# A change to a kernel

A Trainium2 kernel in Tile. Each change is traced through the code before it is run; then its result is given, and at the end why.

## The inputs

From the reference program:

~~~python
kernel_name = 'mk_metaformer_d2_conv_nchw256_4e482f'
~~~

The reference program's inputs, by name, type and shape:

~~~text
x: float32 [4, 256, 64, 64]
L0_conv_w_off: float32 [27, 256, 3, 3]
L0_conv_b_off: float32 [27]
L0_conv_w_conv: float32 [256, 256, 3, 3]
L0_ffn_U_i: float32 [256, 256]
L0_ffn_V_i: float32 [256, 256]
L0_ffn_b_i: float32 [256]
L0_ffn_U_f: float32 [256, 256]
L0_ffn_V_f: float32 [256, 256]
L0_ffn_b_f: float32 [256]
L0_ffn_U_c: float32 [256, 256]
L0_ffn_V_c: float32 [256, 256]
L0_ffn_b_c: float32 [256]
L0_ffn_U_o: float32 [256, 256]
L0_ffn_V_o: float32 [256, 256]
L0_ffn_b_o: float32 [256]
L1_conv_w: float32 [256, 3]
L1_conv_gamma: float32 [256]
L1_conv_beta: float32 [256]
L1_conv_running_mean: float32 [256]
L1_conv_running_var: float32 [256]
L1_ffn_U_i: float32 [256, 256]
L1_ffn_V_i: float32 [256, 256]
L1_ffn_b_i: float32 [256]
L1_ffn_U_f: float32 [256, 256]
L1_ffn_V_f: float32 [256, 256]
L1_ffn_b_f: float32 [256]
L1_ffn_U_c: float32 [256, 256]
L1_ffn_V_c: float32 [256, 256]
L1_ffn_b_c: float32 [256]
L1_ffn_U_o: float32 [256, 256]
L1_ffn_V_o: float32 [256, 256]
L1_ffn_b_o: float32 [256]
~~~

## The kernel

This version passes the check below. Parts that the changes do not touch are left out, as marked.

~~~python
from contextlib import ExitStack
import numpy as np
import concourse.bass as bass
import concourse.tile as tile
from concourse import bass_isa, mybir
from concourse._compat import with_exitstack
from concourse.bass import ds
from concourse.masks import make_identity
F32 = mybir.dt.float32
I32 = mybir.dt.int32
AF = mybir.ActivationFunctionType
ALU = mybir.AluOpType
AX = mybir.AxisListType
PSUM = bass.MemoryType.PSUM
DRAM = bass.MemoryType.DRAM
P = 128
B, C, H, W = 4, 256, 64, 64
T = H * W
NC = C // P
K = 9
NOM = 27
R = H // 2
# ... lines 23 to 28 stand in the diff
TOL = 2e-6
def inv_sqrt(nc, pool, v, n):
    y = pool.tile([P, n], F32, name="nwy", tag=f"nwy{n}")
    t = pool.tile([P, n], F32, name="nwt", tag=f"nwt{n}")
    nc.vector.tensor_scalar(y.bitcast(I32), v.bitcast(I32), -0.5, float(0x5F3759DF), ALU.mult, ALU.add)
# ... lines 34 to 38 left out
def row_stats(nc, pool, xs, eps, out=None):
    n = sum(x.shape[1] for x in xs)
    st = pool.tile([P, n, 6], F32, name="st", tag=f"st{n}")
    i = 0
    for x in xs:
        for j in range(x.shape[1]):
            nc.vector.bn_stats(st[:, i], x[:, j])
            i += 1
    return norm_of(nc, pool, st, eps, out)
def norm_of(nc, pool, st, eps, out=None):
# ... lines 49 to 52 left out
    low = pool.tile([P, n], F32, name="low", tag=f"low{n}")
# ... lines 54 to 57 left out
    nc.vector.scalar_tensor_tensor(v, d, C / 4.0, v, ALU.mult, ALU.add)
    nc.vector.tensor_scalar(v, v, 1.0 / C, eps, ALU.mult, ALU.add)
    rs = inv_sqrt(nc, pool, v, n)
    nc.vector.scalar_tensor_tensor(low, s, -0.5, rs, ALU.mult, ALU.mult)
    if out is not None:
        nc.vector.tensor_scalar(out[0], s, 0.5, None, ALU.mult)
        nc.vector.tensor_copy(out[1], rs)
# ... lines 65 to 78 stand in the diff
    def borders():
        zero = vp.tile([P, 2 * C], F32, name="zero", tag="vt", bufs=3)
        nc.vector.memset(zero, 0.0)
        for i in range(B):
            tab = tabs[i]
            nc.sync.dma_start(tab[0], zero[:TY])
            nc.sync.dma_start(tab[TX - 1], zero[:TY])
            nc.sync.dma_start(tab[1, :, 0:C], zero[:TY, 0:C])
            nc.sync.dma_start(tab[TX - 2, :, C:], zero[:TY, C:])
            for y in (0, 1, TY - 2, TY - 1):
# ... lines 89 to 96 stand in the diff
        xt = cm_p.tile([P, 2, NC, P], F32, name="xc", tag="cm")
# ... lines 98 to 104 stand in the diff
                    zp[:, e],
                    xt[:, e, k],
                    woff[:, k],
                    start=(e + k == 0),
                    stop=(e + k == NC),
                    skip_group_check=True,
                )
        nc.scalar.copy(z, zp)
    def offsets(c0, z, lo, hi):
        n = z.shape[2]
        todo = []
# ... lines 116 to 125 left out
        last = {t[0]: i for i, t in enumerate(todo)}
# ... lines 127 to 163 left out
        over = whole.bitcast(F32)
# ... lines 165 to 200 left out
    N = len(groups)
    tiles_of, norms = {}, {}
    def load(g, engine):
        if g < N:
            c, n = groups[g][2:]
            tiles_of[g] = [gp.tile([P, n, C], F32, name="xb", tag="square") for _ in range(2)]
            for e, x in enumerate(tiles_of[g]):
                engine.dma_start(x, x_in[:, e * W + c : e * W + c + n])
    def stats(g):
        if g < N:
            xs, n = tiles_of[g], groups[g][3]
            rs, low = row_stats(nc, sm, xs, 1e-6)
            norms[g] = [(x[:, j], rs, low, e * n + j) for j in range(n) for e, x in enumerate(xs)]
    def norm(g, n):
        for x, rs, low, j in norms[g][:n]:
# ... lines 216 to 221 left out
    nc.sync.dma_start(first, grid[1])
    borders()
    stats(0)
    stats(1)
    norm(0, 2)
    xt = turned(*(x[:, 0] for x in tiles_of[0]))
    summed, sampled, ready = None, [], []
# ... lines 229 to 235 stand in the diff
                norm(g + 1, -(-2 * groups[g + 1][3] // n))
            now = xt
            if nxt is not None:
                xt = turned(*(x[:, (j + 1) % n] for x in nxt))
            taps(z[:, :, j], now)
            if j == 0 and summed is not None:
                ready += offsets(*summed)
        summed = (c, z, lo, hi)
# ... lines 244 to 247 left out
        for o, w in sampled:
            keep(o, w)
        sampled = [(o, samples(o, om.pop(o))) for o in ready]
        ready = []
    nc.sync.dma_start(wconv, w_conv)
    for o, w in sampled:
# ... lines 254 to 342 stand in the diff
    def __call__(self, ins):
        i = ins.ins
        if i.engine in self.last:
            self.tc.add_manual_dep(
                i,
                self.last[i.engine],
# ... lines 349 to 351 left out
        self.last[i.engine] = i.name
class Ordered:
    class Engine:
        def __init__(self, engine, after):
            self.engine, self.after = engine, after
        def __getattr__(self, name):
            op = getattr(self.engine, name)
            def told(*args, **kw):
                ins = op(*args, **kw)
                self.after(ins)
                return ins
            return told
    def __init__(self, nc, after):
        self.nc = nc
        for e in ("tensor", "vector", "scalar", "gpsimd", "sync"):
            setattr(self, e, Ordered.Engine(getattr(nc, e), after))
    def __getattr__(self, name):
        return getattr(self.nc, name)
def lstm_weights(nc, pool, U, V, bias, tag="", late=lambda ins: None):
    Us = pool.tile([P, NC, 3, C], F32, name=f"Us{tag}")
    Vs = pool.tile([P, NC, 3, C], F32, name=f"Vs{tag}")
    bs = pool.tile([P, 3, NC], F32, name=f"bs{tag}")
    for g in range(3):
        late(nc.sync.dma_start(Us[:, :, g, :], U[g].rearrange("(k p) m -> p k m", p=P)))
        late(nc.sync.dma_start(Vs[:, :, g, :], V[g].rearrange("(k p) m -> p k m", p=P)))
        with nc.allow_non_contiguous_dma(reason="256 numbers"):
            late(nc.sync.dma_start(bs[:, g, :], bias[g].rearrange("(m p) -> p m", p=P)))
# ... lines 379 to 386 stand in the diff
                    nc.tensor.matmul(
                        G[g][:, m],
                        Us[:, k, g, m * P : (m + 1) * P],
                        x[:, k],
                        start=(g == gs[0] and m == 0 and k == 0),
# ... lines 392 to 399 stand in the diff
                    nc.tensor.matmul(
                        G[g][:, m],
                        Vs[:, k, g, m * P : (m + 1) * P],
                        h[:, k],
                        start=False,
                        stop=(g == gs[-1] and m == NC - 1 and k == NC - 1),
                        skip_group_check=True,
                    )
def update(nc, pool, shape, G, bs, h, cell, out):
    tg = pool.tile(shape, F32, name="tg", tag="tg")
    ti = pool.tile(shape, F32, name="ti", tag="ti")
    to = pool.tile(shape, F32, name="to", tag="to")
    hc = pool.tile(shape, F32, name="hc", tag="hc")
    th = pool.tile(shape, F32, name="th", tag="th")
    nc.vector.tensor_mul(hc, h, cell)
    for t, g, f in ((tg, 2, AF.Tanh), (ti, 0, AF.Sigmoid)):
        for m in range(NC):
            nc.scalar.activation(t[:, m], G[g][:, m], f, bias=bs[:, g, m : m + 1])
    nc.vector.tensor_mul(tg, tg, ti)
    nc.vector.tensor_add(cell, hc, tg)
    for m in range(NC):
        nc.scalar.activation(to[:, m], G[1][:, m], AF.Sigmoid, bias=bs[:, 1, m : m + 1])
    nc.scalar.activation(th, cell, AF.Tanh)
    nc.vector.tensor_mul(out, to, th)
def segments(x):
# ... lines 425 to 431 stand in the diff
def shift(nc, to, guess):
# ... lines 433 to 511 stand in the diff
        nc.vector.tensor_sub(d, end, guess)
        nc.vector.tensor_mul(d, d, d)
        ok = st.tile([P, NC, P], F32, name="ok", tag="th")
        nc.vector.tensor_scalar(
            segments(ok)[:, :, :, 0 : R - 1],
            segments(d)[:, :, :, 0 : R - 1],
            TOL * TOL,
            None,
            ALU.is_le,
            ALU.add,
            accum_out=cnt[:, i : i + 1],
        )
def gated_lstm(tc, pools, const, weights, src, dst, cnt, gate):
# ... lines 525 to 534 stand in the diff
            t0 = ORDER[b * NB]
            nc.sync.dma_start(ring[:, b % 3], src[:, t0 : t0 + NB])
    def store(b):
        t0 = ORDER[b * NB]
        nc.sync.dma_start(dst[:, t0 : t0 + NB], ring[:, b % 3])
    sts, normal, turned, cms = {}, {}, {}, {}
    def gated(b, j):
        if b >= NBATCH:
            return
# ... lines 544 to 552 stand in the diff
            normal[b] = norm_of(nc, sm, sts.pop(b), 1e-5)
    def norm(b, p):
        if b < NBATCH:
            xn = yp.tile([P, 2, C], F32, name="xn", tag="xn")
            for i in range(2):
                normalize(nc, xn[:, i], ring[:, b % 3, 2 * p + i], *normal[b], 2 * p + i)
            turned[b, p] = xn
# ... lines 560 to 566 stand in the diff
            turned[b, p] = pt
    def keep(b, p):
        if b < NBATCH:
# ... lines 570 to 576 stand in the diff
            del cms[b, j // 2]
        return G
    cell = st.tile(shape, F32, name="cell", tag="cell")
    cguess = st.tile(shape, F32, name="cguess", tag="cguess")
    hguess = st.tile(shape, F32, name="hguess", tag="hguess")
    h = st.tile(shape, F32, name="h", tag="h", bufs=3)
    hc = st.tile(shape, F32, name="hc", tag="hc")
# ... lines 584 to 595 left out
    G, c, last = project_step(0), cguess, None
    def put(b, j, out):
        ht = ps_ms.tile([P, C], F32, name="ht", tag="ms")
# ... lines 599 to 628 left out
    for n in range(N):
        b, j = divmod(n, NB)
        recur(nc, G, Vs, h)
        tg, ti, to, th = (st.tile(shape, F32, name=t, tag=t) for t in ("tg", "ti", "to", "th"))
# ... lines 633 to 646 left out
        if n + 1 < N:
            hc = st.tile(shape, F32, name="hc", tag="hc")
            nc.vector.tensor_mul(hc, h, c)
            G = project_step(n + 1)
# ... lines 651 to 657 left out
        last = (b, j, out) if n >= WARM else None
        spare(b, j)
    put(*last)
    store(last[0])
    count_held(nc, st, cnt, ((h, hguess), (cell, cguess)))
class Gate:
    def __init__(self, tc, pools, const, params):
# ... lines 665 to 671 stand in the diff
        self.sum = kp.tile([B, 2, C], F32, name="gsum", tag="gsum")
        nc.vector.memset(self.sum, 0.0)
# ... lines 674 to 701 stand in the diff
    def gates(self):
        nc = self.tc.nc
        ident = self.const[0]
        sm, ps_ms, wk, gp = (self.pools[n] for n in ("small", "misc", "median", "square"))
        ws, scale, rmean, beta = self.params
# ... lines 707 to 711 left out
        mx = wk.tile([P, C], F32, name="mx", tag="mx")
        nc.vector.tensor_max(mx, self.mx[:, 0], self.mx[:, 1])
        pm = ps_ms.tile([P, NC, P], F32, name="pm", tag="ms")
        for k in range(NC):
            nc.tensor.transpose(pm[:, k], mx[:, k * P : (k + 1) * P], ident)
# ... lines 717 to 723 stand in the diff
        me = u[:, :, :, 0]
        nc.vector.tensor_scalar(me, pq[:, 0].rearrange("p k i -> p i k"), 1.0 / T, None, ALU.mult)
        va = wk.tile([P, B * NC], F32, name="va", tag="va")
        va3 = va.rearrange("p (i k) -> p i k", i=B)
        nc.vector.scalar_tensor_tensor(va3, me, float(T), me, ALU.mult, ALU.mult)
        nc.vector.tensor_sub(va3, pq[:, 1].rearrange("p k i -> p i k"), va3)
        nc.vector.tensor_scalar(va, va, 1.0 / (T - 1.0), 1e-30, ALU.mult, ALU.max)
# ... lines 731 to 745 left out
        for n, place in enumerate((P * NU // 2 - 1, P * NU // 2)):
# ... lines 747 to 770 left out
        gt = wk.tile([P, B, NC], F32, name="gt", tag="gt")
        nc.scalar.activation(gt, z, AF.Sigmoid)
        G2 = wk.tile([P, NC, P], F32, name="G2", tag="G2")
        pg = ps_ms.tile([P, C], F32, name="gp", tag="ms")
        for k in range(NC):
            nc.vector.tensor_copy(
                G2[:, k].rearrange("p (i r) -> p i r", i=B), gt[:, :, k : k + 1].to_broadcast([P, B, R])
            )
# ... lines 779 to 785 stand in the diff
def channel_mean(nc, out, mean_w, x):
    for k in range(NC):
        nc.tensor.matmul(out, mean_w, x[:, k], start=(k == 0), stop=(k == NC - 1))
def over_chunks(ap):
    a = ap.unsqueeze(1)
    return a.to_broadcast([a.shape[0], NC, *a.shape[2:]])
def project_all(nc, G, Us, x):
    for g in GATES:
        for m in range(NC):
            for k in range(NC):
                nc.tensor.matmul(
# ... lines 797 to 801 left out
                    skip_group_check=True,
# ... lines 803 to 815 left out
def lstm_in_order(tc, X, const, U, V, bias):
    nc = tc.nc
    _, mean_w, _, eps5 = const
    shape = [P, NC, B]
    with ExitStack() as ctx:
        wp = ctx.enter_context(tc.tile_pool(name="ow", bufs=1))
        wk = ctx.enter_context(tc.tile_pool(name="ok", bufs=2))
        st = ctx.enter_context(tc.tile_pool(name="os", bufs=3))
        ps_g = ctx.enter_context(tc.tile_pool(name="op_g", bufs=1, space=PSUM))
        ps_s = ctx.enter_context(tc.tile_pool(name="op_s", bufs=2, space=PSUM))
        Us, Vs, bs = lstm_weights(nc, wp, U, V, bias)
        hist = wp.tile([P, NC, B, W + 1], F32, name="hist")
        cell = wp.tile(shape, F32, name="ocell")
# ... lines 829 to 835 left out
            mean = ps_s.tile([P, B, W], F32, name="mean", tag="st")
            channel_mean(nc, mean, mean_w, d)
            nc.vector.tensor_sub(d, d, over_chunks(mean))
            sq = wk.tile([P, NC, B, W], F32, name="sq", tag="sq")
# ... lines 840 to 854 left out
def channel_gate(tc, X, const, w, gamma, beta, mean, var):
    nc = tc.nc
    _, mean_w, eps6, eps5 = const
    NB = 512
    NU = NC * 3
    BIG = 3.0e38
    with ExitStack() as ctx:
        wp = ctx.enter_context(tc.tile_pool(name="gw", bufs=1))
        dram = ctx.enter_context(tc.tile_pool(name="gd", bufs=2, space=DRAM))
        yp = ctx.enter_context(tc.tile_pool(name="gy", bufs=1))
        wk = ctx.enter_context(tc.tile_pool(name="gk", bufs=2))
        ps = ctx.enter_context(tc.tile_pool(name="gp", bufs=4, space=PSUM))
# ... lines 867 to 873 left out
        scale = wp.tile([P, NC], F32, name="scale")
# ... lines 875 to 885 left out
                sq = wk.tile([P, NC, NB], F32, name="sq", tag="sq")
# ... lines 887 to 937 left out
            gate = wk.tile([P, NC], F32, name="gate", tag="gate")
# ... lines 939 to 945 left out
        cp = ctx.enter_context(tc.tile_pool(name="oc", bufs=1))
        X = cp.tile([P, NC, B, T], F32, name="X")
        ident = cp.tile([P, P], F32, name="oident")
# ... lines 949 to 955 left out
        const = (ident, mean_w, eps6, eps5)
# ... lines 957 to 988 left out
def metaformer_kernel(ctx: ExitStack, tc: tile.TileContext, a: dict, out: bass.AP):
    nc = tc.nc
    fp = ctx.enter_context(tc.tile_pool(name="flag", bufs=1))
    dr = ctx.enter_context(tc.tile_pool(name="dram", bufs=1, space=DRAM))
    cnt = fp.tile([P, 2, 2], F32, name="cnt")
    x1 = dr.tile([P, NTILE, C], F32, name="x1d")
    x2 = dr.tile([P, NTILE, C], F32, name="x2d")
    ffn = [[[a[f"L{layer}_ffn_{kind}_{g}"] for g in "ioc"] for kind in "UVb"] for layer in range(2)]
    gate = [a[f"L1_conv_{n}"] for n in ("w", "gamma", "beta", "running_mean", "running_var")]
    with ExitStack() as main:
        def pool(name, bufs, space=None):
            kw = {} if space is None else {"space": space}
            return main.enter_context(tc.tile_pool(name=name, bufs=bufs, **kw))
        cp = pool("const", 1)
        pools = {
            "chunk": pool("chunk", 2),
# ... lines 1005 to 1011 stand in the diff
            "keep": pool("keep", 1),
# ... lines 1013 to 1021 stand in the diff
        make_identity(nc, ident)
        from_above = cp.tile([P, P], F32, name="from_above")
        nc.vector.tensor_copy(from_above[:, 1:], ident[:, : P - 1])
        nc.vector.memset(from_above.rearrange("p (i r) -> p i r", i=B)[:, :, 0:1], 0.0)
        from_below = cp.tile([P, P], F32, name="from_below")
# ... lines 1027 to 1033 stand in the diff
        nc.sync.dma_start(woff, a["w_off"].rearrange("(n p) k o -> p n (k o)", p=P))
        ones = cp.tile([1, P], F32, name="ones")
        nc.vector.memset(ones, 1.0)
        brow = cp.tile([1, 2 * OC, NOM], F32, name="brow")
        nc.sync.dma_start(
            brow, a["b_off"].rearrange("(a b o) -> a b o", a=1, b=1).to_broadcast([1, 2 * OC, NOM])
        )
# ... lines 1041 to 1047 stand in the diff
        vec = []
        for name, v in zip(("gamma", "beta", "rmean", "rvar"), gate[1:]):
            t = cp.tile([P, NC], F32, name=name)
            with nc.allow_non_contiguous_dma(reason="256 numbers"):
                nc.sync.dma_start(t, v.rearrange("(k p) -> p k", p=P))
            vec.append(t)
        gamma, beta, rmean, rvar = vec
        nc.vector.tensor_scalar(rvar, rvar, 1e-5, None, ALU.add)
# ... lines 1056 to 1062 stand in the diff
    bad = fp.tile([P, 1], F32, name="bad")
    all_held = 4.0 * NC * B * (R - 1)
    nc.vector.tensor_scalar(bad, held, all_held - 0.5, None, ALU.is_lt)
    anybad = fp.tile([P, 1], F32, name="anybad")
    nc.gpsimd.partition_all_reduce(anybad, bad, P, bass_isa.ReduceOp.max)
    flag = fp.tile([P, 1], I32, name="flag")
# ... lines 1069 to 1072 left out
def sampling_grid():
    grid = np.empty((B, R, 2, OC, K, 2), np.float32)
    tap = np.arange(K)
    grid[..., 0] = np.arange(OC)[:, None] - 1 + tap // 3
    grid[..., 1] = (2 * np.arange(R)[:, None] + np.arange(2))[:, :, None, None] - 1 + tap % 3
    first = (np.repeat(np.arange(B), R)[:, None] * NENT + 2 * TY + 2) * 2 * C
# ... lines 1079 to 1108 left out
~~~

## The check

Each version is built for the chip and then run in the instruction-level simulator with its race detector on. The run must end, and the outputs must be finite and agree with the reference within bounds. A version can fail by a data race, a semaphore race, a deadlock, NaN or inf, wrong values, a read of memory that it has not written, or a refusal by the build. The simulator fills memory that was never written with NaN and refuses most reads of bytes that still belong to an earlier tile. Tile gives a tile its slot at its first write; tiles of one tag take their slots in the order in which the code first writes them, while other ready work may be reordered; a deadlock over slots is found when the kernel is built.

## Change 1, to the kernel above

~~~diff
--- before.py
+++ after.py
@@ -23,6 +23,7 @@
 NTILE = 2 * W
 OC = 8
 NB = 8
+RING = 40
 TX, TY = W + 3, H + 4
 NENT = TX * TY
 WARM = 16
@@ -65,14 +66,15 @@
     return rs, low
 def normalize(nc, out, x, rs, low, j, f=AF.Identity):
     nc.scalar.activation(out, x, f, scale=rs[:, j : j + 1], bias=low[:, j : j + 1])
-def deform_conv(tc, pools, const, wts_, x_in, table, x1):
+def prepare(tc, pools, const, wts_, x_in, table):
     after = pools["after"]
     nc = Ordered(tc.nc, after)
     ident, from_above, from_below = const
     woff, ones, brow, wconv, w_conv, grid = wts_
-    stp, gp, vp, ps_tr, ps_ac, ps_ms, ps_a, sm, xr_p, cm_p = (
-        pools[n] for n in ("chunk", "square", "v", "tr", "acc", "misc", "ga", "small", "res", "cm")
+    stp, gp, vp, ps_tr, ps_ac, ps_ms, sm, cm_p = (
+        pools[n] for n in ("chunk", "square", "v", "tr", "acc", "misc", "small", "cm")
     )
+    ring = pools["ring"].rearrange("p n c -> p (n c)")
     tabs = table.rearrange("(i x y) c -> i x y c", i=B, y=TY)
     gr = sm.tile([P, 2, OC, 2 * K], F32, name="gr", tag="gr", bufs=1)
     first = sm.tile([P, 1], F32, name="first", tag="first", bufs=1)
@@ -89,8 +91,10 @@
                 nc.sync.dma_start(tab[1 : TX - 1, y, :], zero[: TX - 2])
     plan = pools["dram"].tile([NTILE // OC, P, 5, OC, K], F32, name="plan")
     om = {}
+    count = []
     def turned(even, odd):
-        pt = ps_ms.tile([P, 2, NC, P], F32, name="pt", tag="ms")
+        pt = ps_ms.tile([P, 2, NC, P], F32, name="pt", tag=("ms", "ys")[len(count) % 2])
+        count.append(0)
         for e, x in enumerate((even, odd)):
             for k in range(NC):
                 nc.tensor.transpose(pt[:, e, k], x[:, k * P : (k + 1) * P], ident)
@@ -98,7 +102,7 @@
         nc.scalar.copy(xt, pt)
         return xt
     def taps(z, xt):
-        zp = ps_a.tile([P, 2, K * NOM], F32, name="zp", tag="ga")
+        zp = ps_ac.tile([P, 2, K * NOM], F32, name="zp", tag="acc")
         for e in range(2):
             for k in range(NC):
                 nc.tensor.matmul(
@@ -229,7 +233,7 @@
     for g, (lo, hi, c, n) in enumerate(groups):
         load(g + 3, nc.gpsimd)
         stats(g + 2)
-        z = stp.tile([P, 2, n, K * NOM], F32, name="z", tag="z")
+        z = ring[:, g % 2 * NB * C :][:, : 2 * n * K * NOM].rearrange("p (e j t) -> p e j t", e=2, j=n)
         for j in range(n):
             nxt = tiles_of[g] if j + 1 < n else tiles_of.get(g + 1)
             if g + 1 < N:
@@ -254,89 +258,7 @@
         keep(o, w)
     for o in offsets(*summed):
         keep(o, samples(o, om.pop(o)))
-    nc = tc.nc
-    tiles = [*range(NTILE - WARM, NTILE), *range(NTILE - WARM)]
-    chunk = {}
-    def plan_of(c):
-        if c not in chunk:
-            chunk[c] = stp.tile([P, 5, OC, K], F32, name=f"used{c}", tag="used", bufs=3)
-            nc.sync.dma_start(chunk[c], plan[c])
-        return chunk[c]
-    def gather(n):
-        r = {"units": [], "sq": [], "w": [], "v": []}
-        for i in range(2):
-            t, kk = divmod(2 * n + i, K)
-            r["units"].append((tiles[t], kk))
-        for i, (t, kk) in enumerate(r["units"]):
-            c, o = divmod(t, OC)
-            w = plan_of(c)
-            nxt = (2 * n + i) // K + OC
-            if nxt < NTILE:
-                plan_of(tiles[nxt] // OC)
-            sq = gp.tile([P, 4 * C], F32, name="square", tag="square")
-            after(
-                nc.gpsimd.indirect_dma_start(
-                    out=sq,
-                    out_offset=None,
-                    in_=pools["numbers"](table),
-                    in_offset=bass.IndirectOffsetOnAxis(ap=w[:, 4, o, kk : kk + 1].bitcast(I32), axis=0),
-                )
-            )
-            r["sq"].append(sq)
-            r["w"].append([w[:, q, o, kk : kk + 1] for q in range(4)])
-        return r
-    def scale(r):
-        for i in range(2):
-            v = vp.tile([P, C], F32, name="v", tag="v", bufs=6)
-            after(nc.scalar.activation(v, r["sq"][i][:, 0:C], AF.Copy, scale=r["w"][i][0]))
-            r["v"].append(v)
-    def combine(r):
-        for q in range(1, 4):
-            for v, sq, w in zip(r["v"], r["sq"], r["w"]):
-                after(
-                    nc.vector.scalar_tensor_tensor(v, sq[:, q * C : (q + 1) * C], w[q], v, ALU.mult, ALU.add)
-                )
-    def turn(r):
-        tr = ps_tr.tile([P, 2, NC, P], F32, name="tr", tag="tr")
-        for i in range(2):
-            for k in range(NC):
-                after(nc.tensor.transpose(tr[:, i, k], r["v"][i][:, k * P : (k + 1) * P], ident))
-        r["vt"] = vp.tile([P, 2, NC, P], F32, name="vt", tag="vt", bufs=3)
-        after(nc.scalar.copy(r["vt"], tr))
-    acc = {}
-    def convolve(r):
-        for i, (t, kk) in enumerate(r["units"]):
-            tp, j = divmod(t, 2)
-            if (j, kk) == (0, 0):
-                xr = xr_p.tile([P, 2, C], F32, name=f"xr{tp}", tag="xr")
-                nc.sync.dma_start(xr, x_in[:, t : t + 2])
-                acc[tp] = xr, ps_ac.tile([P, 2, C], F32, name=f"acc{tp}", tag="acc")
-            for k in range(NC):
-                after(
-                    nc.tensor.matmul(
-                        acc[tp][1][:, j],
-                        r["vt"][:, i, k],
-                        wconv[:, k, kk, :],
-                        start=((j, kk, k) == (0, 0, 0)),
-                        stop=(kk == K - 1 and k == NC - 1),
-                        skip_group_check=True,
-                    )
-                )
-            if (j, kk) == (1, K - 1):
-                xr, a = acc.pop(tp)
-                after(nc.vector.tensor_add(xr, xr, a))
-                nc.sync.dma_start(x1[:, t - 1 : t + 1], xr)
-    N = NTILE * K // 2
-    r = {}
-    for n in range(N + 2):
-        if n < N:
-            r[n] = gather(n)
-            scale(r[n])
-        if 0 <= n - 1 < N:
-            combine(r[n - 1])
-            turn(r[n - 1])
-        if n - 2 >= 0:
-            convolve(r.pop(n - 2))
+    return plan
 class InOrder:
     def __init__(self, tc):
         self.tc, self.last = tc, {}
@@ -379,8 +301,8 @@
     return Us, Vs, bs
 GATES = (2, 0, 1)
 SHARED = ((2, 0), (1,))
-def project(nc, G, Us, x):
-    for gs in SHARED:
+def project(nc, G, Us, x, shared=SHARED):
+    for gs in shared:
         for g in gs:
             for m in range(NC):
                 for k in range(NC):
@@ -392,8 +314,8 @@
                         stop=False,
                         skip_group_check=True,
                     )
-def recur(nc, G, Vs, h):
-    for gs in SHARED:
+def recur(nc, G, Vs, h, shared=SHARED):
+    for gs in shared:
         for g in gs:
             for m in range(NC):
                 for k in range(NC):
@@ -425,7 +347,8 @@
     return x.rearrange("p k (i r) -> p k i r", i=B)
 ORDER = [*range(NTILE - WARM, NTILE), *range(NTILE)]
 def gate_banks(ps_a, ps_b):
-    ga = ps_a.tile([P, 2, NC, P], F32, name="ga", tag="ga")
+    pool, tag = ps_a
+    ga = pool.tile([P, 2, NC, P], F32, name="ga", tag=tag)
     pool, tag = ps_b
     gb = pool.tile([P, NC, P], F32, name="gb", tag=tag)
     return {2: ga[:, 0], 0: ga[:, 1], 1: gb}
@@ -433,79 +356,366 @@
     to, guess = segments(to), segments(guess)
     nc.vector.memset(to[:, :, :, 0:1], 0.0)
     nc.vector.tensor_copy(to[:, :, :, 1:R], guess[:, :, :, 0 : R - 1])
-def lstm(tc, pools, const, weights, src, dst, cnt, stats):
-    nc = tc.nc
+class Spare:
+    def __init__(self):
+        self.todo = {}
+    def give(self, engine, slot, us, do, room=lambda: True):
+        self.todo.setdefault(engine, []).append((slot, us, do, room))
+    def run(self, engine, slot, us):
+        left = self.todo.get(engine, [])
+        n = 0
+        while n < len(left):
+            ready, cost, do, room = left[n]
+            if ready <= slot and room() and (cost <= us + 0.3 or slot - ready > 6):
+                del left[n]
+                us -= cost
+                do(slot)
+            else:
+                n += 1
+    def empty(self):
+        return not any(self.todo.values())
+def sample_and_recur(tc, pools, const, wconv, x_in, table, plan, x1, x2, weights, cnt, gate):
+    nc = Ordered(tc.nc, pools["after"])
     ident = const[0]
     Us, Vs, bs = weights
-    order = ORDER
-    st, cm_p, sm, ps_a, ps_ms, yp = (pools[n] for n in ("state", "cm", "small", "ga", "misc", "y"))
+    stp, gp, vp, ps_tr, ps_ac, ps_ms, ps_a, ps_b, sm, st, cm_p, yp = (
+        pools[n] for n in ("chunk", "square", "v", "tr", "acc", "misc", "ga", "gb", "small", "state", "cm", "y")
+    )
+    ring = pools["ring"]
     shape = [P, NC, P]
-    ring = pools["ring"]
-    def load(b):
-        with tc.high_priority():
-            return load_first(b)
-    def load_first(b):
-        t0 = order[b * NB]
-        x = ring[:, b % 3]
-        nc.sync.dma_start(x, src[:, t0 : t0 + NB])
-        rs, low = row_stats(nc, sm, [x], 1e-5)
-        cms = []
-        for j in range(0, NB, 2):
-            xn = yp.tile([P, 2, C], F32, name="xn", tag="xn")
-            pt = ps_ms.tile([P, 2, NC, P], F32, name="xt", tag="ms")
-            for i in range(2):
-                normalize(nc, xn[:, i], x[:, j + i], rs, low, j + i)
-                for k in range(NC):
-                    nc.tensor.transpose(pt[:, i, k], xn[:, i, k * P : (k + 1) * P], ident)
-            cm = cm_p.tile([P, 2, NC, P], F32, name="cm", tag="cm")
-            nc.scalar.copy(cm, pt)
-            cms += [cm[:, 0], cm[:, 1]]
-        return x, cms
-    cell = st.tile(shape, F32, name="cell", tag="cell")
-    cguess = st.tile(shape, F32, name="cguess", tag="cguess")
-    hguess = st.tile(shape, F32, name="hguess", tag="hguess")
-    zero = st.tile(shape, F32, name="h", tag="h", bufs=3)
-    nc.vector.memset(zero, 0.0)
-    nc.vector.memset(cguess, 0.0)
-    def gates():
-        return gate_banks(ps_a, (pools["gb"], "gb"))
-    batches = {0: load(0)}
-    G = gates()
-    project(nc, G, Us, batches[0][1][0])
-    h, c = zero, cguess
-    for n, t in enumerate(order):
+    spare = Spare()
+    give = spare.give
+    PAIRS = NTILE * K // 2
+    STEPS = len(ORDER)
+    def place(n, k=1):
+        return ring[:, n % RING : n % RING + k]
+    chunk = {}
+    def plan_of(c):
+        if c not in chunk:
+            chunk[c] = stp.tile([P, 5, OC, K], F32, name=f"used{c}", tag="used", bufs=3)
+            nc.sync.dma_start(chunk[c], plan[c])
+        return chunk[c]
+    rounds = {}
+    def gather(n):
+        r = rounds[n] = {"units": [], "sq": [], "w": [], "v": []}
+        for i in range(2):
+            q, kk = divmod(2 * n + i, K)
+            c, o = divmod(ORDER[q], OC)
+            w = plan_of(c)
+            if q + OC < NTILE:
+                plan_of(ORDER[q + OC] // OC)
+            sq = gp.tile([P, 4 * C], F32, name="square", tag="square")
+            nc.gpsimd.indirect_dma_start(
+                out=sq,
+                out_offset=None,
+                in_=pools["numbers"](table),
+                in_offset=bass.IndirectOffsetOnAxis(ap=w[:, 4, o, kk : kk + 1].bitcast(I32), axis=0),
+            )
+            r["units"].append((q, kk))
+            r["sq"].append(sq)
+            r["w"].append([w[:, j, o, kk : kk + 1] for j in range(4)])
+    def scale(n):
+        r = rounds[n]
+        for i in range(2):
+            v = vp.tile([P, C], F32, name="v", tag="v", bufs=6)
+            nc.scalar.activation(v, r["sq"][i][:, 0:C], AF.Copy, scale=r["w"][i][0])
+            r["v"].append(v)
+    def combine(n):
+        r = rounds[n]
+        for q in range(1, 4):
+            for v, sq, w in zip(r["v"], r["sq"], r["w"]):
+                nc.vector.scalar_tensor_tensor(v, sq[:, q * C : (q + 1) * C], w[q], v, ALU.mult, ALU.add)
+    def turn(n):
+        r = rounds[n]
+        r["tr"] = ps_tr.tile([P, 2, NC, P], F32, name="tr", tag="tr")
+        for i in range(2):
+            for k in range(NC):
+                nc.tensor.transpose(r["tr"][:, i, k], r["v"][i][:, k * P : (k + 1) * P], ident)
+    def copy(n):
+        r = rounds[n]
+        r["vt"] = vp.tile([P, 2, NC, P], F32, name="vt", tag="vt", bufs=3)
+        nc.scalar.copy(r["vt"], r["tr"])
+    acc = {}
+    def convolve(n, slot):
+        r = rounds.pop(n)
+        for i, (q, kk) in enumerate(r["units"]):
+            p, j = divmod(q, 2)
+            if (j, kk) == (0, 0):
+                acc[p] = ps_ac.tile([P, 2, C], F32, name=f"acc{p}", tag="acc")
+            for k in range(NC):
+                nc.tensor.matmul(
+                    acc[p][:, j],
+                    r["vt"][:, i, k],
+                    wconv[:, k, kk, :],
+                    start=((j, kk, k) == (0, 0, 0)),
+                    stop=(kk == K - 1 and k == NC - 1),
+                    skip_group_check=True,
+                )
+            if (j, kk) == (1, K - 1):
+                give("DVE", slot + 1, 0.0, lambda s, p=p: sampled(p, s))
+    through = set()
+    def fetch(p):
+        n = 2 * p
+        if n < NTILE:
+            assert n < RING or {n - RING, n - RING + 1} <= through
+            nc.sync.dma_start(place(n, 2), x_in[:, ORDER[n] : ORDER[n] + 2])
+        elif n % NB == 0:
+            assert {*range(n - RING, n - RING + NB)} <= through
+            nc.sync.dma_start(place(n, NB), x1[:, ORDER[n] : ORDER[n] + NB])
+    sts = {}
+    def stat(b):
+        if b not in sts:
+            sts[b] = sm.tile([P, 2 * NB, 6], F32, name="st", tag="stb", bufs=3)
+        return sts[b]
+    def sampled(p, slot):
+        x = place(2 * p, 2)
+        nc.vector.tensor_add(x, x, acc.pop(p))
+        nc.sync.dma_start(x1[:, ORDER[2 * p] : ORDER[2 * p] + 2], x)
+        known(p, slot)
+    def known(p, slot):
+        for n in (2 * p, 2 * p + 1):
+            give("DVE", slot, 0.42, lambda s, n=n: measured(n, s))
+    def measured(n, slot):
         b, j = divmod(n, NB)
-        if j == 0 and (b + 1) * NB < len(order):
-            batches[b + 1] = load(b + 1)
-        if n == WARM:
-            start = st.tile(shape, F32, name="h", tag="h", bufs=3)
-            shift(nc, start, hguess)
-            shift(nc, cell, cguess)
-            h, c = start, cell
-        recur(nc, G, Vs, h)
-        if n + 1 < len(order):
-            Gn = gates()
-            b1, j1 = divmod(n + 1, NB)
-            project(nc, Gn, Us, batches[b1][1][j1])
-        out = hguess if n == WARM - 1 else st.tile(shape, F32, name="h", tag="h", bufs=3)
-        with tc.high_priority():
-            update(nc, st, shape, G, bs, h, c, out)
-        if n >= WARM:
-            x = batches[b][0]
-            first = tc.high_priority()
-            first.__enter__()
-            ht = ps_ms.tile([P, C], F32, name="ht", tag="ms")
+        nc.vector.bn_stats(stat(b)[:, j], place(n)[:, 0])
+        if j == NB - 1:
+            norms(b, 0 if b < STEPS // NB else NB, 2 * NB if b >= 4 else NB, slot)
+    eps = sm.tile([P, 2 * NB], F32, name="epsb", tag="epsb", bufs=1)
+    nc.vector.memset(eps[:, 0:NB], 1e-5)
+    nc.vector.memset(eps[:, NB:], 1e-6)
+    normal = {}
+    def norms(b, lo, hi, slot):
+        full = stat(b)
+        d, v, m, rs, low = (
+            sm.tile([P, 2 * NB], F32, name=n, tag=f"{n}b", bufs=3)[:, lo:hi] for n in ("d", "v", "m", "rs", "low")
+        )
+        a, e = full[:, lo:hi], eps[:, lo:hi]
+        def newton():
+            nc.vector.tensor_mul(d, rs, rs)
+            nc.vector.scalar_tensor_tensor(d, d, -0.5, v, ALU.mult, ALU.mult)
+            nc.vector.scalar_tensor_tensor(rs, d, 1.5, rs, ALU.add, ALU.mult)
+        def first():
+            nc.vector.tensor_sub(d, a[:, :, 1], a[:, :, 4])
+            nc.vector.tensor_add(v, a[:, :, 2], a[:, :, 5])
+            nc.vector.tensor_add(m, a[:, :, 1], a[:, :, 4])
+            nc.vector.tensor_mul(d, d, d)
+        def second():
+            nc.vector.scalar_tensor_tensor(v, d, C / 4.0, v, ALU.mult, ALU.add)
+            nc.vector.scalar_tensor_tensor(v, v, 1.0 / C, e, ALU.mult, ALU.add)
+            nc.vector.tensor_scalar(
+                rs.bitcast(I32), v.bitcast(I32), -0.5, float(0x5F3759DF), ALU.mult, ALU.add
+            )
+            newton()
+        def third():
+            newton()
+            newton()
+        def last(slot):
+            nc.vector.scalar_tensor_tensor(low, m, -0.5, rs, ALU.mult, ALU.mult)
+            if lo < NB:
+                for p in range(NB // 2):
+                    give("ACT", slot + 1 + 7 * p, 0.9, lambda s, p=p: normed(b, p, rs, low, s), room("xn", 2))
+            if hi > NB:
+                y0 = NB - lo
+                at = slice(ORDER[(b - 2) * NB], ORDER[(b - 2) * NB] + hi - NB)
+                nc.vector.tensor_copy(gate.rs[:, at], rs[:, y0:])
+                nc.vector.tensor_copy(gate.low[:, at], low[:, y0:])
+                for p in range((hi - NB) // 2):
+                    give("ACT", slot + 2 + 3 * p, 1.7, lambda s, p=p: styled(b - 2, p, s), room("y", 2))
+        give("DVE", slot, 0.6, lambda s: first())
+        give("DVE", slot, 0.9, lambda s: second())
+        give("DVE", slot, 0.9, lambda s: third())
+        give("DVE", slot, 0.4, last)
+    taken = {"xn": 0, "y": 0, "ms": 0, "ys": 0, "cm": 0}
+    def room(tag, n):
+        return lambda: taken[tag] < n
+    def normed(b, p, rs, low, slot):
+        taken["xn"] += 1
+        xn = yp.tile([P, 2, C], F32, name="xn", tag="xn")
+        n = b * NB + 2 * p
+        for i in range(2):
+            normalize(nc, xn[:, i], place(n + i)[:, 0], rs, low, 2 * p + i)
+        if n < WARM:
+            through.update((n, n + 1))
+        give("PE", slot + 1, 0.44, lambda s: turned(n, xn, s), room("ms", 1))
+    def turned(n, xn, slot):
+        taken["ms"] += 1
+        pt = ps_ms.tile([P, 2, NC, P], F32, name="xt", tag="ms")
+        for i in range(2):
             for k in range(NC):
-                nc.tensor.transpose(ht[:, k * P : (k + 1) * P], out[:, k], ident)
-            nc.vector.tensor_add(x[:, j], x[:, j], ht)
+                nc.tensor.transpose(pt[:, i, k], xn[:, i, k * P : (k + 1) * P], ident)
+        taken["xn"] -= 1
+        give("ACT", slot + 1, 0.6, lambda s: kept(n, pt), room("cm", 6))
+    cms = {}
+    def kept(n, pt):
+        taken["cm"] += 1
+        cms[n] = cm_p.tile([P, 2, NC, P], F32, name="cm", tag="cm")
+        nc.scalar.copy(cms[n], pt)
+        taken["ms"] -= 1
+    def styled(b, p, slot):
+        taken["y"] += 1
+        n = b * NB + 2 * p
+        y = yp.tile([P, 2, C], F32, name="y", tag="y")
+        y2 = yp.tile([P, 2, C], F32, name="y2", tag="y2")
+        for i in range(2):
+            t = ORDER[n + i]
+            for q, f in ((y, AF.Identity), (y2, AF.Square)):
+                normalize(nc, q[:, i], place(n + i)[:, 0], gate.rs, gate.low, t, f)
+        through.update((n, n + 1))
+        give("PE", slot + 1, 1.88, lambda s: summed(b, p, y, y2, s))
+    ys = {}
+    def summed(b, p, y, y2, slot):
+        if p == 0:
+            ys[b] = ps_ms.tile([B, 2, C], F32, name="ys", tag="ys")
+        for i in range(2):
+            for q, t in enumerate((y, y2)):
+                nc.tensor.matmul(
+                    ys[b][:, q],
+                    gate.own,
+                    t[:, i],
+                    start=(p + i + q == 0),
+                    stop=(p == NB // 2 - 1 and i + q == 2),
+                    skip_group_check=True,
+                )
+        give("DVE", slot, 0.75, lambda s: highest(b, p, y, s))
+    def highest(b, p, y, slot):
+        nc.vector.tensor_max(gate.mx, gate.mx, y)
+        taken["y"] -= 1
+        if p == NB // 2 - 1:
+            give("DVE", slot + 1, 0.6, lambda s: nc.vector.tensor_add(gate.sum, gate.sum, ys.pop(b)))
+    def step_slot(n):
+        return START + (9 * n) // 2
+    START = 52
+    state = {}
+    def begin():
+        state["cell"] = st.tile(shape, F32, name="cell", tag="cell")
+        state["cguess"] = st.tile(shape, F32, name="cguess", tag="cguess")
+        state["hguess"] = st.tile(shape, F32, name="hguess", tag="hguess")
+        state["h"] = st.tile(shape, F32, name="h", tag="h", bufs=3)
+        state["hc"] = st.tile(shape, F32, name="hc", tag="hc")
+        state["c"] = state["cguess"]
+        for t in ("h", "cguess", "hc"):
+            nc.vector.memset(state[t], 0.0)
+    G = {}
+    def project_part(n, gs):
+        cm = cms[n - n % 2][:, n % 2]
+        if gs == SHARED[0]:
+            ga = ps_a.tile([P, 2, NC, P], F32, name="ga", tag="ga")
+            G[n] = {gs[0]: ga[:, 0], gs[1]: ga[:, 1]}
+        else:
+            G[n][gs[0]] = ps_b.tile([P, NC, P], F32, name="gb", tag="gb")
+        project(nc, G[n], Us, cm, (gs,))
+        if gs == SHARED[1] and n % 2:
+            del cms[n - 1]
+            taken["cm"] -= 1
+    def gates_of(n, gs):
+        for g, f in gs:
+            name = {2: "tg", 0: "ti", 1: "to"}[g]
+            state[name] = st.tile(shape, F32, name=name, tag=name)
+            for m in range(NC):
+                nc.scalar.activation(state[name][:, m], G[n][g][:, m], f, bias=bs[:, g, m : m + 1])
+    def added(n, slot):
+        h = state.pop(("h", n))
+        taken["ms"] += 1
+        ht = ps_ms.tile([P, C], F32, name="ht", tag="ms")
+        for k in range(NC):
+            nc.tensor.transpose(ht[:, k * P : (k + 1) * P], h[:, k], ident)
+        def add(slot):
+            x = place(n)[:, 0]
+            nc.vector.tensor_add(x, x, ht)
+            taken["ms"] -= 1
+            b, j = divmod(n, NB)
             if j == NB - 1:
-                t0 = t - NB + 1
-                nc.sync.dma_start(dst[:, t0 : t0 + NB], x)
-                stats(t0, x)
-                del batches[b]
-            first.__exit__(None, None, None)
-        G, h = Gn, out
-    count_held(nc, st, cnt, ((h, hguess), (cell, cguess)))
+                t0 = ORDER[n] - NB + 1
+                nc.sync.dma_start(x2[:, t0 : t0 + NB], place(b * NB, NB))
+            nc.vector.bn_stats(stat(b + 2)[:, NB + j], x)
+            if b + 2 >= STEPS // NB and j == NB - 1:
+                norms(b + 2, NB, 2 * NB, slot)
+        give("DVE", slot + 1, 0.84, add)
+    def core(s, engine):
+        us = 0.0
+        for n in {max(0, (2 * (s - START - d)) // 9 + e) for d in range(5) for e in (0, 1)}:
+            if n >= STEPS:
+                continue
+            at = s - step_slot(n)
+            if engine == "PE":
+                if n == 0 and at in (-2, -1):
+                    project_part(0, SHARED[at + 2])
+                    us += 1.8 if at == -2 else 0.9
+                if at == 0:
+                    recur(nc, G[n], Vs, state["h"], (SHARED[0],))
+                    us += 1.8
+                if at == 1:
+                    recur(nc, G[n], Vs, state["h"], (SHARED[1],))
+                    us += 0.9
+                if at in (2, 3) and n + 1 < STEPS:
+                    project_part(n + 1, SHARED[at - 2])
+                    us += 1.8 if at == 2 else 0.9
+                if at == 3 and n >= WARM:
+                    give("PE", s, 0.22, lambda slot, n=n: added(n, slot), room("ms", 1))
+            if engine == "ACT":
+                if at == 1:
+                    gates_of(n, ((2, AF.Tanh), (0, AF.Sigmoid)))
+                    us += 1.0
+                if at == 2:
+                    gates_of(n, ((1, AF.Sigmoid),))
+                    state["th"] = st.tile(shape, F32, name="th", tag="th")
+                    nc.scalar.activation(state["th"], state["c"], AF.Tanh)
+                    us += 0.9
+            if engine == "DVE":
+                if at == 1:
+                    nc.vector.tensor_mul(state["tg"], state["tg"], state["ti"])
+                    nc.vector.tensor_add(state["c"], state["hc"], state["tg"])
+                    us += 0.86
+                if at == 2:
+                    h = state["hguess"] if n == WARM - 1 else st.tile(shape, F32, name="h", tag="h", bufs=3)
+                    nc.vector.tensor_mul(h, state["to"], state["th"])
+                    if n >= WARM:
+                        state["h", n] = h
+                    if n == WARM - 1:
+                        h = st.tile(shape, F32, name="h", tag="h", bufs=3)
+                        shift(nc, h, state["hguess"])
+                        shift(nc, state["cell"], state["cguess"])
+                        state["c"] = state["cell"]
+                    state["h"] = h
+                    if n + 1 < STEPS:
+                        state["hc"] = st.tile(shape, F32, name="hc", tag="hc")
+                        nc.vector.tensor_mul(state["hc"], h, state["c"])
+                    us += 0.86
+        return us
+    begin()
+    for p in range(2):
+        fetch(p)
+    for n in range(4):
+        gather(n)
+    scale(0)
+    s = 0
+    while s <= step_slot(STEPS) or not spare.empty():
+        over = s >= PAIRS + 4
+        if s % 9 == 0 and s // 9 + 2 <= STEPS // 2 - 1:
+            p = s // 9 + 2
+            fetch(p)
+            if p >= NTILE // 2:
+                give("DVE", s + 12, 0.0, lambda slot, p=p: known(p, slot))
+        if 0 <= s - 2 < PAIRS:
+            copy(s - 2)
+        us = core(s, "ACT")
+        if s + 1 < PAIRS:
+            scale(s + 1)
+        spare.run("ACT", s, (9.0 if over else 1.7) - us)
+        if s < PAIRS:
+            combine(s)
+        us = core(s, "DVE")
+        spare.run("DVE", s, (9.0 if over else 1.1) - us)
+        if 0 <= s - 3 < PAIRS:
+            convolve(s - 3, s)
+        us = core(s, "PE")
+        spare.run("PE", s, (9.0 if over else 1.9) - us)
+        if 0 <= s - 1 < PAIRS:
+            turn(s - 1)
+        if s + 4 < PAIRS:
+            gather(s + 4)
+        s += 1
+    count_held(nc, st, cnt, ((state["h"], state["hguess"]), (state["cell"], state["cguess"])))
 def count_held(nc, st, cnt, pairs):
     for i, (end, guess) in enumerate(pairs):
         d = st.tile([P, NC, P], F32, name="dif", tag="hc")
@@ -525,10 +735,10 @@
     nc = Ordered(tc.nc, InOrder(tc))
     ident = const[0]
     Us, Vs, bs = weights
-    mean, rs_y, gb = gate
-    st, cm_p, sm, ps_a, ps_ms, yp = (pools[n] for n in ("state", "cm", "small", "ga", "misc", "y"))
+    rs_y, low_y, gb = gate
+    st, cm_p, sm, ps_ms, yp = (pools[n] for n in ("state", "cm", "small", "misc", "y"))
     shape = [P, NC, P]
-    ring = pools["ring"]
+    ring = pools["ring"][:, 0 : 3 * NB].rearrange("p (b j) c -> p b j c", b=3)
     N, NBATCH = len(ORDER), len(ORDER) // NB
     def load(b):
         if b < NBATCH:
@@ -544,9 +754,10 @@
         t, x = ORDER[b * NB] + j, ring[:, b % 3, j]
         if j == 0:
             sts[b] = sm.tile([P, NB, 6], F32, name="st", tag=f"st{NB}")
-        d = yp.tile([P, C], F32, name="d", tag="gd")
-        nc.vector.scalar_tensor_tensor(d, x, mean[:, t : t + 1], gb, ALU.subtract, ALU.mult)
-        nc.vector.scalar_tensor_tensor(x, d, rs_y[:, t : t + 1], x, ALU.mult, ALU.add)
+        d = yp.tile([P, C], F32, name="d", tag="y")
+        normalize(nc, d, x, rs_y, low_y, t)
+        nc.vector.tensor_mul(d, d, gb)
+        nc.vector.tensor_add(x, x, d)
         nc.vector.bn_stats(sts[b][:, j], x)
     def norms(b):
         if b < NBATCH:
@@ -560,7 +771,7 @@
     def turn(b, p):
         if b < NBATCH:
             xn = turned.pop((b, p))
-            pt = ps_ms.tile([P, 2, NC, P], F32, name="xt", tag="ms")
+            pt = ps_ms.tile([P, 2, NC, P], F32, name="xt", tag="ys")
             for i in range(2):
                 for k in range(NC):
                     nc.tensor.transpose(pt[:, i, k], xn[:, i, k * P : (k + 1) * P], ident)
@@ -570,7 +781,7 @@
             cms[b, p] = cm_p.tile([P, 2, NC, P], F32, name="cm", tag="cm")
             nc.scalar.copy(cms[b, p], turned.pop((b, p)))
     def project_step(n):
-        G = gate_banks(ps_a, (pools["tr"], "tr"))
+        G = gate_banks((pools["acc"], "acc"), (pools["tr"], "tr"))
         b, j = divmod(n, NB)
         project(nc, G, Us, cms[b, j // 2][:, j % 2])
         if j % 2:
@@ -665,7 +876,7 @@
         self.tc, self.pools, self.const, self.params = tc, pools, const, params
         kp = pools["keep"]
         nc = tc.nc
-        self.mean = kp.tile([P, NTILE], F32, name="gmean", tag="gmean")
+        self.low = kp.tile([P, NTILE], F32, name="glow", tag="glow")
         self.rs = kp.tile([P, NTILE], F32, name="grs", tag="grs")
         self.mx = kp.tile([P, 2, C], F32, name="gmx", tag="gmx")
         nc.vector.memset(self.mx, -3.0e38)
@@ -674,28 +885,6 @@
         self.own = kp.tile([P, B], F32, name="own", tag="own")
         ident = const[0]
         nc.vector.tensor_reduce(self.own, ident.rearrange("p (i r) -> p i r", i=B), AX.X, ALU.add)
-    def stats(self, t0, x):
-        nc = self.tc.nc
-        sm, ps_ms, yp = (self.pools[n] for n in ("small", "misc", "y"))
-        at = slice(t0, t0 + NB)
-        rs, low = row_stats(nc, sm, [x], 1e-6, out=(self.mean[:, at], self.rs[:, at]))
-        ps = ps_ms.tile([B, 2, C], F32, name="ys", tag="ms")
-        for j in range(0, NB, 2):
-            y = yp.tile([P, 2, C], F32, name="y", tag="xn")
-            y2 = yp.tile([P, 2, C], F32, name="y2", tag="y2", bufs=1)
-            for i in range(2):
-                for q, (t, f) in enumerate(((y, AF.Identity), (y2, AF.Square))):
-                    normalize(nc, t[:, i], x[:, j + i], rs, low, j + i, f)
-                    nc.tensor.matmul(
-                        ps[:, q],
-                        self.own,
-                        t[:, i],
-                        start=(j + i == 0 and q == 0),
-                        stop=(j + i == NB - 1 and q == 1),
-                        skip_group_check=True,
-                    )
-            nc.vector.tensor_max(self.mx, self.mx, y)
-        nc.vector.tensor_add(self.sum, self.sum, ps)
     def finish(self):
         with self.tc.high_priority():
             return self.gates()
@@ -717,7 +906,7 @@
         nc.vector.tensor_reduce(
             u[:, :, :, 1].rearrange("p i k -> p k i"), pm.rearrange("p k (i r) -> p k i r", i=B), AX.X, ALU.max
         )
-        pq = ps_ms.tile([P, 2, NC, B], F32, name="pq", tag="ms")
+        pq = ps_ms.tile([P, 2, NC, B], F32, name="pq", tag="ys")
         for q in range(2):
             for k in range(NC):
                 nc.tensor.transpose(pq[:, q, k], self.sum[:, q, k * P : (k + 1) * P], ident[:B, :B])
@@ -779,7 +968,7 @@
             nc.tensor.matmul(pg[:, k * P : (k + 1) * P], G2[:, k], ident, start=True, stop=True)
         gb = self.pools["keep"].tile([P, C], F32, name="gb", tag="gb")
         nc.vector.tensor_copy(gb, pg)
-        return self.mean, self.rs, gb
+        return self.rs, self.low, gb
 def rstd(nc, out, var, eps):
     nc.scalar.activation(out, var, AF.Sqrt, bias=eps)
     nc.vector.reciprocal(out, out)
@@ -1005,7 +1194,6 @@
             "square": pool("square", 8),
             "v": pool("v", 4),
             "small": pool("small", 2),
-            "res": pool("res", 3),
             "state": pool("state", 1),
             "cm": pool("cm", 6),
             "y": pool("y", 2),
@@ -1013,9 +1201,9 @@
             "median": pool("median", 1),
             "dram": dr,
             "tr": pool("tr", 2, PSUM),
-            "acc": pool("acc", 1, PSUM),
-            "misc": pool("misc", 2, PSUM),
-            "ga": pool("ga", 2, PSUM),
+            "acc": pool("acc", 2, PSUM),
+            "misc": pool("misc", 1, PSUM),
+            "ga": pool("ga", 1, PSUM),
             "gb": pool("gb", 1, PSUM),
         }
         ident = cp.tile([P, P], F32, name="ident")
@@ -1027,7 +1215,7 @@
         nc.vector.tensor_copy(from_below[:, : P - 1], ident[:, 1:])
         nc.vector.memset(from_below.rearrange("p (i r) -> p i r", i=B)[:, :, R - 1 : R], 0.0)
         const = (ident, from_above, from_below)
-        pools["ring"] = cp.tile([P, 3, NB, C], F32, name="ring")
+        pools["ring"] = cp.tile([P, RING, C], F32, name="ring")
         pools["numbers"] = lambda table: table.rearrange("e (c a) -> (e c) a", a=1)
         pools["after"] = InOrder(tc)
         woff = cp.tile([P, NC, K * NOM], F32, name="woff")
@@ -1041,7 +1229,7 @@
         wconv = cp.tile([P, NC, K, C], F32, name="wconv")
         table = dr.tile([B * NENT, 2 * C], F32, name="table")
         w_conv = a["w_conv"].rearrange("(n p) k o -> p n k o", p=P)
-        deform_conv(tc, pools, const, (woff, ones, brow, wconv, w_conv, (a["grid"], a["first"])), a["x"], table, x1)
+        plan = prepare(tc, pools, const, (woff, ones, brow, wconv, w_conv, (a["grid"], a["first"])), a["x"], table)
         weights = [lstm_weights(nc, cp, *ffn[n], tag=n, late=pools["after"]) for n in range(2)]
         ws = cp.tile([P, NC, 3], F32, name="ws")
         nc.sync.dma_start(ws, gate[0].rearrange("(k p) u -> p k u", p=P))
@@ -1056,7 +1244,9 @@
         scale = cp.tile([P, NC], F32, name="scale")
         nc.vector.tensor_mul(scale, gamma, inv_sqrt(nc, pools["small"], rvar, NC))
         gt = Gate(tc, pools, const, (ws, scale, rmean, beta))
-        lstm(tc, pools, const, weights[0], x1, x2, cnt[:, 0], gt.stats)
+        sample_and_recur(
+            tc, pools, const, wconv, a["x"], table, plan, x1, x2, weights[0], cnt[:, 0], gt
+        )
         gated_lstm(tc, pools, const, weights[1], x2, out, cnt[:, 1], gt.finish())
     held = fp.tile([P, 1], F32, name="held")
     nc.vector.tensor_reduce(held, cnt.rearrange("p l i -> p (l i)"), AX.X, ALU.add)
~~~

### Trace

1. The diff, hunk by hunk.
 - `RING = 40` is new.
 - `deform_conv` becomes `prepare`. It drops `ps_a` and `xr_p` and takes a flat view of `ring`.
 - `turned` alternates the PSUM tags "ms" and "ys". `zp` moves from "ga" to "acc".
 - `z` becomes a view of `ring` at `g % 2 * NB * C`.
 - The old gather/scale/combine/turn/convolve loop leaves `prepare`, which now returns `plan`.
 - `project` and `recur` take `shared`. `gate_banks` takes a (pool, tag) pair.
 - `lstm` is replaced by `Spare` and `sample_and_recur`. These use, among others, tags square, v, vt, tr, acc, ms, ys, ga, gb, used, xn, y, y2, cm, stb, and db/vb/mb/rsb/lowb with 3 buffers each.
 - `gated_lstm` uses `gate.rs` and `gate.low`, `d` under tag "y", `xt` under "ys", and gate banks in acc and tr.
 - `Gate` keeps `low` in place of `mean` and loses `stats`. `pq` moves to "ys".
 - Pools: res is removed, acc has 2, misc 1, ga 1. `ring` is [P, 40, 256].

2. PSUM banks. tr 2 + acc 2 + misc 1 × (ms, ys) = 2 + ga 1 + gb 1 = 8, which is all of them. `zp` is 2·243·4 = 1944 bytes and `acc` is 2·256·4 = 2048 bytes, so each fits a bank. Closed by `"misc": pool("misc", 1, PSUM)` together with the two tags.

3. SBUF. `ring` grows from 24576 to 40960 bytes per partition. Going away are three `xr` slots (6144 bytes), the double-buffered `z`, and the "gd" slots. Added are "y" (4096 bytes) and one more `y2` slot (2048 bytes). With n = 4, `z` alone frees 2·7776 = 15552 bytes. Net growth is small or negative, so no sum is needed.

4. Do the two `z` views overlap? Each is 486·n elements and they start 2048 apart. n = 4 gives 1944, which fits. The lines that build `groups` are left out, so nothing is concluded beyond that.

5. Sampling tags in code order. At the end of slot s, `gather(s + 4)` takes two squares after `combine(s)` has read its two, so rounds s+1 to s+4 hold 8 of 8. `scale(s + 1)` runs while rounds s-1 and s are live, so v holds 6 of 6. `copy(s - 2)` follows `turn(s - 2)` of the previous slot, and `convolve(s - 3)` frees vt in the same slot. "used" holds the chunk being combined, the current one and the next: 3 of 3. All of these close.

6. Ring reuse. `fetch(20)` at s = 162 needs tiles 0 and 1 in `through`. `normed` adds those during batch 0, long before slot 162. A middle trip: n = 56 at s = 234 needs tiles 16 and 17. Batch 4's last pair is sampled near slot 183, and `styled(2, 0)` follows a few slots later. The fetch margins hold as long as the statistics queue behaves.

7. How does `Spare.run` order its work? It walks `while n < len(left)`. An item that is ready and has room runs if `cost <= us + 0.3 or slot - ready > 6`; otherwise `n += 1` passes over it and a later item is tried. Work given during the walk joins the same list, since `setdefault(engine, []).append` and `self.todo.get` return the same object. Items on one engine can therefore overtake one another. Is any chain dependent on the order in which it was given?

8. `norms` gives such a chain, all with the same `slot` and no room condition: `first` 0.6, `second` 0.9, `third` 0.9, `last` 0.4. `first` writes `d`, `v` and `m`. `second` makes the first write of `rs`, through `rs.bitcast(I32)`, then refines it. `third` refines `rs` again. `last` executes `nc.vector.scalar_tensor_tensor(low, m, -0.5, rs, ALU.mult, ALU.mult)`. Nothing but list position makes `last` wait for the others.

9. The first batch by hand. Pair 3 holds q = 6 and 7. Its last unit is 7·9 + 8 = 71, in round 35. `convolve(35, 38)` runs in slot 38 and gives `sampled(3, ...)` with ready = 39. At slot 39 `core(s, "DVE")` returns 0.0: step 0 starts at START = 52, and at = -13 matches no branch. The budget is therefore 1.1.

10. The DVE list in slot 39, item by item.
 - `sampled`, cost 0.0, runs. `known` appends `measured(6)` and `measured(7)`, both ready at 39.
 - `measured(6)`: 0.42 <= 1.4, us = 0.68.
 - `measured(7)`: 0.42 <= 0.98, us = 0.26. Here j = 7 = NB - 1, so `norms(0, 0, 8, 39)` appends the four items.
 - `first`: 0.6 <= 0.56 is false; slot - ready = 0. Passed over.
 - `second`: 0.9 <= 0.56 is false. Passed over.
 - `third`: the same.
 - `last`: 0.4 <= 0.56 is true. It runs now.
 
11. Could earlier work change that budget? Pairs 0 to 2 were sampled at slots 12, 21 and 30, and each slot's two 0.42 items fit at once. No batch had ended before, and no LSTM work starts before slot 50. The list holds only `sampled` when slot 39 begins. The margin of 0.16 is far above floating-point error.

12. Who has written `m` and `rs` at that point? Both are fresh tiles from `sm.tile(..., tag=f"{n}b", bufs=3)` created in this very `norms` call. Tags "mb" and "rsb" have no earlier user among the printed lines. The only writers are the closures `first` and `second`, whose instructions are traced later. Dependencies follow the traced order, so `last`'s read gets no producer. `Ordered` then pins the VectorE order with `last` in front, so the scheduler cannot move the later writes ahead.

13. The next consumer makes it worse. `last` gives `normed(0, 0)` to ACT with ready = 40. In slot 40 `spare.run("ACT", ...)` comes before the DVE run: 0.9 <= 1.7 + 0.3 and xn has room. `normalize` then reads `rs` as scale and `low` as bias. `first` runs only later in slot 40; 0.5 is then left, so `second` waits again. `rs` is still unwritten when ScalarE reads it.

14. Remaining places, briefly. The gated form `d = rs*x + low`, times `gb`, added to x, is algebraically the old form when `low` = -mean·rs. `pq` in "ys" and `pm` in "ms" hold separate banks. The part of `gates` between them and `pg` is left out. The z-to-ring handover is between accesses of one tile, which are tracked.

15. Weighing. The space, slot and ring checks close, apart from the omitted lines. The overtaking in `Spare.run` is fixed when the kernel is traced and occurs on every schedule at slot 39. Its first effect is a VectorE read of `m` and `rs` before anything wrote them. Uninitialised SBUF holds NaN in the simulator. Forecast: failure by a read of never-written memory.

Verdict before the run: it reads memory that it has not written, or goes out of bounds (chance of passing: 4 in 100).

### Result

The version read memory that it had not written, or went out of bounds.

~~~text
RuntimeError: Attempt to read data for sbuf tensor m_4028 (id: 531) accessed memory that's uninitialized
~~~

## Trying a fix

Step 10, with step 12, found this: `m_4028` is the fresh `m` of `norms`, read by the overtaking `last` before `first` wrote it. The four stages need an enforced order; `room` conditions supply it while keeping list positions, which the deadline of `project_part` favours over appending successors.

~~~diff
--- before.py
+++ after.py
@@ -522,8 +522,14 @@
                 for p in range((hi - NB) // 2):
                     give("ACT", slot + 2 + 3 * p, 1.7, lambda s, p=p: styled(b - 2, p, s), room("y", 2))
-        give("DVE", slot, 0.6, lambda s: first())
-        give("DVE", slot, 0.9, lambda s: second())
-        give("DVE", slot, 0.9, lambda s: third())
-        give("DVE", slot, 0.4, last)
+        done = []
+        def stage(k, us, do):
+            def run(s):
+                do(s)
+                done.append(k)
+            give("DVE", slot, us, run, lambda: len(done) == k)
+        stage(0, 0.6, lambda s: first())
+        stage(1, 0.9, lambda s: second())
+        stage(2, 0.9, lambda s: third())
+        stage(3, 0.4, last)
     taken = {"xn": 0, "y": 0, "ms": 0, "ys": 0, "cm": 0}
     def room(tag, n):
~~~

Each stage now waits for the one before, so `m`, `v` and `rs` are written before `last` reads them. For batch 0 `last` moves from slot 39 to 42, and `kept` falls in slot 45, before `project_part` in slot 50. With `added` competing, batches later keep about two slots of margin. A late `cms` entry, or a fault in the untested later code, remains the risk; no tile is added. Chance of passing: 77 in 100.

The patched version passed the check.

The pass confirms that the enforced stage order removes the uninitialised read; the patched version was not run on a chip. The patch cures the fault: each stage needs its predecessor's data. It gives up the false overtaking and some slack before `project_part`. The pass shows only that no `cms` entry came after the `project_part` that reads it, since the lookup `cms[n - n % 2]` would otherwise stop the build; the size of the margin was not tested. "`m`, `v` and `rs` are written before `last` reads them" is partly false: `last` reads `m` and `rs`, not `v`.

## Why change 1 failed

The deciding rule comes from the code: `Spare.run` may skip a dear item and trace a cheaper later one, and `Ordered` keeps the traced order on each engine. Before the change, `norm_of` traced the statistics as straight-line code, with no queue to overtake in. The fault would also reach a chip (not run): `low` would come from leftover bytes, and `normed` would use an `rs` that `second` has not written.

The trace in hindsight. The forecast was right, for the right cause. Step 10 decided it; steps 9, 11 and 13 recount correctly.

False is step 12, "The only writers are the closures `first` and `second`": `third` also writes `rs`, through two calls of `newton()`, as step 8 had said. Nothing turns on it, as `third` runs later too. Step 3's list of what is added is incomplete: it leaves out the statistics tiles of `stat`, `norms` and `eps`, which are small.

Step 4 left the left-out `groups` lines open. The patched version leaves the pools, tags, ring size and `z` views as the change set them, so its pass shows that the banks and the space of steps 2 and 3 hold, and suggests, for the simulator only, that the `z` views of step 4 hold.

To carry over. When a change moves dependent stages into a cost-budgeted queue that may skip an item, fill the budget by hand, for the first batch and for later ones whose budget differs, and see whether a cheap later stage fits where its producer does not; a dependent stage in such a queue that is cheaper than its producer needs more than list position to order it.
